# A change to a kernel

A Trainium2 kernel in raw Bass. Each change is traced through the code before it is run; then its result is given, and at the end why.

## The inputs

From the reference program:

~~~python
kernel_name = 'mk_adaln_d1_jaxref_r4_21b4d1'
~~~

The reference program's inputs, by name, type and shape:

~~~text
L0_attn_x: float32 [1, 4096, 512]
L0_attn_w_qkv: float32 [512, 1536]
L0_attn_w_out: float32 [512, 512]
L0_attn_ln_scale: float32 [32]
L0_attn_ln_bias: float32 [32]
L0_ffn_w_gate: float32 [512, 2048]
L0_ffn_w_up: float32 [512, 2048]
L0_ffn_w_down: float32 [2048, 512]
L0_c: float32 [1, 512]
L0_wmod: float32 [512, 3072]
~~~

## The kernel

This version passes the check below. Parts that the changes do not touch are left out, as marked.

~~~python
from contextlib import ExitStack
import numpy as np
import concourse.bass as bass
from concourse import mybir
# ... lines 5 to 13 stand in the diff
H = 16
D = E // H
INNER = 2048
KT = E // P
NB = N // P
CHUNK = 512
NCH = N // CHUNK
BPC = CHUNK // P
HPG = P // D
NG = H // HPG
EPS = 1e-5
START = 1
ROPE_BASE = 10000.0
def setup_phase(nc, keep, ins):
    with ExitStack() as ctx:
        sb = lambda name, shape, dt=F32: ctx.enter_context(nc.sbuf_tensor(name, shape, dt))
        sem = lambda name: ctx.enter_context(nc.semaphore(name))
        ident, gate_a, gate_b, cols = keep["ident"], keep["gate_a"], keep["gate_b"], keep["cols"]
        c_col = sb("c_col", [P, KT])
        silu_c = sb("silu_c", [P, KT])
        silu_wide = sb("silu_wide", [P, KT, P])
        wmod = sb("wmod", [P, KT, 6 * E])
        mod = sb("mod", [P, 6, E])
        gate_abs = sb("gate_abs", [P, 2, E])
        gate_neg = sb("gate_neg", [P, 2, E])
        gate_sign = sb("gate_sign", [P, 2, E])
        picked = sb("picked", [P, 4 * KT, P])
        mod_ps = [ctx.enter_context(nc.psum_tensor(f"mod_ps{s}", [P, E], F32)) for s in range(6)]
# ... lines 42 to 54 left out
        def _(sp):
            sp.dma_start(c_col[:, :], ins["c"].rearrange("o (k p) -> p (o k)", p=P), allow_slow_non_contiguous=True).then_inc(c_loaded, 16)
            for s in range(6):
                sp.dma_start(wmod[:, :, s * E:(s + 1) * E], wmod_v[:, :, s * E:(s + 1) * E]).then_inc(wmod_loaded[s], 16)
            for h in range(HPG):
                sp.dma_start(keep["qk_scale"][h * D:(h + 1) * D, :], ins["ln_scale"].unsqueeze(1)).then_inc(cols_loaded, 16)
                sp.dma_start(keep["qk_bias"][h * D:(h + 1) * D, :], ins["ln_bias"].unsqueeze(1)).then_inc(cols_loaded, 16)
# ... lines 62 to 80 left out
        def _(pe):
            pe.wait_ge(wide_done, 1)
            for s in range(6):
                pe.wait_ge(wmod_loaded[s], 16)
                for k in range(KT):
                    mm = pe.matmul(mod_ps[s][:, :], silu_wide[:, k, :], wmod[:, k, s * E:(s + 1) * E],
# ... lines 87 to 89 left out
        def _(dve):
# ... lines 91 to 98 left out
            steps = 0
# ... lines 100 to 110 left out
def projection_phase(nc, keep, ins, qk_scr, v_scr):
    with ExitStack() as ctx:
        sb = lambda name, shape, dt=F32: ctx.enter_context(nc.sbuf_tensor(name, shape, dt))
        pb = lambda name, shape: ctx.enter_context(nc.psum_tensor(name, shape, F32))
        sem = lambda name: ctx.enter_context(nc.semaphore(name))
        ident, cols, eps = keep["ident"], keep["cols"], keep["eps"]
# ... lines 117 to 120 left out
        x_in = [sb(f"x_in{i}", [P, E]) for i in range(2)]
# ... lines 122 to 126 left out
        xn = [sb(f"xn{i}", [P, E]) for i in range(2)]
        hT = [sb(f"hT{i}", [P, KT, P]) for i in range(2)]
# ... lines 129 to 148 left out
        x_loaded = [sem(f"x_loaded{i}") for i in range(2)]
# ... lines 150 to 154 left out
        xn_ready = sem("xn_ready")
        xT_ready = sem("xT_ready")
        hT_ready = sem("hT_ready")
# ... lines 158 to 170 left out
        turned = sem("turned")
# ... lines 172 to 177 left out
        x_v = ins["x"].rearrange("o (t p) e -> (o t) p e", p=P)
# ... lines 179 to 184 left out
        def steps(eng, step):
# ... lines 186 to 192 left out
        def wait(eng, s, value):
            if not isinstance(value, int) or value > 0:
                eng.wait_ge(s, value)
        def dmas(t, par):
            return (t - par) * 8
# ... lines 198 to 226 left out
        def _(pe):
            def step(s, par):
                if live(s + 1):
# ... lines 230 to 232 left out
                    for k in range(KT):
                        mm = pe.transpose(xT_ps[:, k, :], xn[1 - par][:, k * P:(k + 1) * P], ident[:, :])
                    mm.then_inc(xT_ready, 1)
                if live(s - 3):
# ... lines 237 to 239 left out
                    for c in range(QK // P):
                        mm = pe.transpose(qkT_ps[:, c * P:(c + 1) * P], qkn[:, c * HPG:(c + 1) * HPG, :], ident[:, :])
                    mm.then_inc(turned, 1)
                if live(s):
# ... lines 244 to 247 left out
                    for c in range(2):
                        for k in range(KT):
                            mm = pe.matmul(qk_ps[par][:, c * H:(c + 1) * H, :], hT[par][:, k, :],
# ... lines 251 to 253 left out
                    for k in range(KT):
                        mm = pe.matmul(v_ps[:, :], hT[par][:, k, :], wqkv[:, k, 2 * E:3 * E],
# ... lines 256 to 330 left out
        def _(act):
            def step(s, par):
                odd = 1 - par
                if live(s - 2):
# ... lines 335 to 337 left out
                    act.activation(csq[:, :, :], cent[par][:, :, :], ACT.Square).then_inc(csq_ready, 1)
                if live(s - 3):
                    t = s - 3
                    wait(act, turned, t + 1)
                    wait(act, round_ready, t)
                    wait(act, rest_ready, t)
                    act.activation(qkT[:, :], qkT_ps[:, :], ACT.Identity, bias=keep["qk_bias"][:, :],
                                   scale=keep["qk_scale"][:, :]).then_inc(qkT_ready, 1)
                if live(s - 1):
                    t = s - 1
                    wait(act, v_summed, t + 1)
                    wait(act, v_stored[odd], dmas(t, odd))
                    act.activation(v_out[odd][:, :], v_ps[:, :], ACT.Copy).then_inc(v_ready, 1)
                if live(s - 2):
                    t = s - 2
                    wait(act, hvar_ready, t + 1)
                    act.activation(hstd[:, :], hvar[:, :], ACT.Sqrt, bias=eps[:, :], scale=1.0 / D).then_inc(hstd_ready, 1)
                if live(s + 2):
                    t = s + 2
                    wait(act, xstat_done, t * 2 + 2)
                    act.activation(x_std[:, :], x_mv[:, 1:2], ACT.Sqrt, bias=eps[:, :]).then_inc(xstd_done, 1)
            steps(act, step)
        @block.gpsimd
        def _(pool):
            def step(s, par):
                odd = 1 - par
                if live(s - 1):
# ... lines 365 to 368 left out
                    pool.tensor_tensor(rot[:, :, :], rot_cos[:, :, :], rot_sin[:, :, :], ALU.add).then_inc(rot_ready, 1)
                if live(s - 3):
                    t = s - 3
                    wait(pool, round_ready, t + 1)
                    wait(pool, rest_stored[odd], dmas(t, odd))
                    pool.tensor_tensor(qk_rest[odd][:, :, :].rearrange("p c n -> p (c n)"), qkT[:, :],
                                       qk_round[odd][:, :, :].rearrange("p c n -> p (c n)").bitcast(F32),
                                       ALU.subtract).then_inc(rest_ready, 1)
                if live(s - 1):
                    t = s - 1
                    wait(pool, hmean_ready, t + 1)
                    wait(pool, qkn_ready, t - 1)
                    wait(pool, csq_ready, t - 1)
# ... lines 382 to 388 stand in the diff
        QBUF, SQBUF, POWBUF, LAG = 4, 3, 5, 3
        PAIR = 2
        HALVES = HPG // PAIR
        k_stack = sb("k_stack", [P, HPG, N], F32R)
        v_grp = sb("v_grp", [P, NB, P])
        q_stack = [sb(f"q_stack{i}", [P, HPG, CHUNK], F32R) for i in range(QBUF)]
        squares = [sb(f"squares{i}", [P, PAIR, CHUNK]) for i in range(SQBUF)]
        powers = [sb(f"powers{i}", [P, PAIR, CHUNK]) for i in range(POWBUF)]
# ... lines 397 to 402 stand in the diff
        k_loaded = [sem(f"k_loaded{c}") for c in range(NCH)]
        q_loaded = [sem(f"q_loaded{i}") for i in range(QBUF)]
        kv_free = sem("kv_free")
        q_free = sem("q_free")
# ... lines 407 to 409 left out
        masked_ready = sem("masked_ready")
        select_open = sem("select_open")
        powers_ready = sem("powers_ready")
        powers_used = sem("powers_used")
# ... lines 414 to 419 stand in the diff
        chunk_end = [max(u for u, x in enumerate(half_steps) if x[0] == j) for j in range(NCH)]
        last_use = {max(u for u, x in enumerate(half_steps) if x[1] == BPC * c + BPC - 1): c for c in range(NCH)}
        def first_query(u):
            j, i, _ = half_steps[u]
            return max(0, i - BPC * j) * P
        k_src = qk_scr[:, E:2 * E, :].rearrange("a (g h d) n -> a g d h n", g=NG, h=HPG)
# ... lines 426 to 431 stand in the diff
        block = ctx.enter_context(nc.Block())
        @block.sync
        def _(sp):
            with sp.Fori(0, NG) as g:
                for c in range(NCH):
                    sp.wait_ge(kv_free, g * NCH + (c + 1))
                    for a, part in enumerate(K_PARTS):
                        sp.dma_start(k_stack[a * D:(a + 1) * D, :, c * CHUNK:(c + 1) * CHUNK].bitcast(F32),
                                     k_src[part, g, :, :, c * CHUNK:(c + 1) * CHUNK]).then_inc(k_loaded[c], 16)
                    sp.dma_start(v_grp[:, c * BPC:(c + 1) * BPC, :],
                                 v_src[g, :, c * BPC:(c + 1) * BPC, :]).then_inc(k_loaded[c], 16)
                    sp.wait_ge(ones_ready, 1)
                    sp.wait_ge(q_free, g * NCH + (c + 1))
# ... lines 445 to 450 stand in the diff
            pe.sem_inc(kv_free, NCH)
            pe.sem_inc(q_free, QBUF)
            pe.wait_ge(ones_ready, 1)
            def scores(g, u):
                j, i, half = half_steps[u]
                n0 = first_query(u)
                if i == 0 and half == 0:
                    pe.wait_ge(q_loaded[j % QBUF], (g * (NCH // QBUF) + (j // QBUF + 1)) * (16 * len(Q_PARTS)))
                if i == BPC * j and half == 0:
                    pe.wait_ge(k_loaded[j], (g + 1) * (16 * KV_DMAS))
                pe.wait_ge(squares_ready, g * U + max(u - 1, 0) + START)
                for h in range(PAIR):
                    hh = half * PAIR + h
                    mm = pe.matmul(score_ps[u % 2][:, h, n0:], k_stack[:, hh, i * P:(i + 1) * P],
                                   q_stack[j % QBUF][:, hh, n0:], start=True, stop=True)
                mm.then_inc(scores_ready, 1)
            def weigh(g, st):
                j, i, _ = half_steps[HALVES * st]
                n0 = first_query(HALVES * st)
                first, last = i == 0, i == BPC * (j + 1) - 1
                if first:
                    pe.wait_ge(att_ready, g * NCH + max(j - 1, 0) + START)
                for half in range(HALVES):
                    u = HALVES * st + half
                    pe.wait_ge(powers_ready, g * U + (u + 1) + START)
                    for h in range(PAIR):
                        hh = half * PAIR + h
                        mm = pe.matmul(num_ps[j % 2][hh * D:(hh + 1) * D, n0:], v_grp[:, i, hh * D:(hh + 1) * D],
                                       powers[u % POWBUF][:, h, n0:], start=first, stop=last)
                if HALVES * st + 1 in last_use:
                    mm.then_inc(kv_free, 1)
                for half in range(HALVES):
                    u = HALVES * st + half
                    for h in range(PAIR):
                        hh = half * PAIR + h
                        mm = pe.matmul(den_ps[j % 2][hh * D:(hh + 1) * D, n0:], ones[:, :],
                                       powers[u % POWBUF][:, h, n0:], start=first, stop=last)
                        if h == 0 and u in chunk_end:
                            mm.then_inc(q_free, 1)
                    mm.then_inc(powers_used, 1)
            with pe.Fori(0, NG) as g:
# ... lines 492 to 498 left out
        def _(act):
            act.sem_inc(squares_ready, START)
            with act.Fori(0, NG) as g:
                for u in range(U):
                    n0 = first_query(u)
                    act.wait_ge(scores_ready, g * U + (u + 1))
                    act.wait_ge(powers_ready, g * U + max(u - SQBUF + 1, 0) + START)
                    act.activation(squares[u % SQBUF][:, :, n0:], score_ps[u % 2][:, :, n0:], ACT.Square).then_inc(squares_ready, 1)
        @block.gpsimd
        def _(pool):
            with pool.Fori(0, NG) as g:
                for n, u in enumerate(diagonals):
                    n0 = first_query(u)
                    pool.wait_ge(squares_ready, g * U + (u + 1) + START)
                    pool.sem_inc(select_open, 1)
                    corner = squares[u % SQBUF][:, :, n0:n0 + P]
                    pool.affine_select(out=corner, in_=corner, compare_op=ALU.is_ge, fill=0.0, base=0,
                                       pattern=[[0, PAIR], [1, P]], channel_multiplier=-1).then_inc(masked_ready, 1)
                    if u in chunk_end:
# ... lines 518 to 523 stand in the diff
        def _(dve):
            dve.sem_inc(powers_ready, START)
            dve.sem_inc(att_ready, START)
            dve.memset(ones[:, :], 1.0).then_inc(ones_ready, 1)
            def normalise(g, j):
                dve.wait_ge(powers_used, g * U + (chunk_end[j] + 1) + START)
                dve.reciprocal(inv_den[:, :], den_ps[j % 2][:, :]).then_inc(inverse_ready, 1)
                dve.wait_ge(inverse_ready, g * NCH + (j + 1))
                if j >= 2:
                    dve.wait_ge(att_stored[j % 2], (g * (NCH // 2) + j // 2) * 16)
                dve.tensor_tensor(att[j % 2][:, :], num_ps[j % 2][:, :], inv_den[:, :], ALU.mult).then_inc(att_ready, 1)
            with dve.Fori(0, NG) as g:
                for u in range(U):
                    j, i, half = half_steps[u]
                    n0 = first_query(u)
                    if u in diagonals:
                        dve.wait_ge(masked_ready, g * len(diagonals) + (diagonals.index(u) + 1))
                    else:
                        dve.wait_ge(squares_ready, g * U + (u + 1) + START)
                    dve.wait_ge(powers_used, g * U + max(u - POWBUF + 1, 0) + START)
                    sq = squares[u % SQBUF][:, :, n0:]
# ... lines 545 to 592 stand in the diff
        norm_open = sem("norm_open")
        std_ready = sem("std_ready")
# ... lines 595 to 600 stand in the diff
        hid_ready = sem("hid_ready")
        size_ready = sem("size_ready")
# ... lines 603 to 783 stand in the diff
    att_scr = nc.dram_tensor("att_scr", [E, N], F32).ap()
    with ExitStack() as ctx:
        sb = lambda name, shape: ctx.enter_context(nc.sbuf_tensor(name, shape, F32))
        keep = {
            "ident": sb("ident", [P, P]),
            "gate_a": sb("gate_a", [P, E]),
            "gate_b": sb("gate_b", [P, E]),
            "cols": sb("cols", [P, 4, KT]),
# ... lines 792 to 801 stand in the diff
    "ln_bias": "L0_attn_ln_bias", "w_gate": "L0_ffn_w_gate", "w_up": "L0_ffn_w_up", "w_down": "L0_ffn_w_down",
    "c": "L0_c", "wmod": "L0_wmod",
}
def rope_table():
    inv_freq = np.float32(1.0) / np.power(np.float32(ROPE_BASE), np.arange(0, D, 2, dtype=np.float32) / np.float32(D))
# ... lines 807 to 810 left out
def kernel(**inputs):
# ... lines 812 to 816 left out
    ins = {name[3:]: nc.dram_tensor(name, a.shape, mybir.dt.from_np(a.dtype), kind="ExternalInput").ap()
           for name, a in arrays.items()}
    out = nc.dram_tensor("out", (1, N, E), F32, kind="ExternalOutput").ap()
    adaln_kernel(nc, ins, out)
    r = _run(nc, [arrays], core_ids=[0])
    return r.results[0]["out"]
~~~

## The check

Each version is built for the chip and then run in the instruction-level simulator with its race detector on. The run must end, and the outputs must be finite and agree with the reference within bounds. A version can fail by a data race, a semaphore race, a deadlock, NaN or inf, wrong values, a read of memory that it has not written, or a refusal by the build. The simulator fills memory that was never written with NaN and refuses most reads of bytes that still belong to an earlier tile. The race detector takes semaphore waits and drains, with what follows from them, as order. Queue order serves between TensorE's matmuls and transposes, except in the row-tile case below; on another engine it does not order a compute instruction's write after an earlier compute instruction's read, whatever the distance. It also counts as data races, when nothing orders them, two engines on one PSUM bank and 32-partition quadrant, reads included; two matmuls from different row tiles of one tiling mode into one bank and quadrant; and two Pool instructions in which different Q7 cores both read or both write the same 16 partitions, the cores being counted from each operand's start partition. A wait on an engine's compute instruction covers its earlier compute instructions. Most reads of SBUF or PSUM bytes last written under another tensor's name are refused, padding included.

## Change 1, to the kernel above

~~~diff
--- before.py
+++ after.py
@@ -5,9 +5,12 @@
 F32 = mybir.dt.float32
 F32R = mybir.dt.float32r
 BF16 = mybir.dt.bfloat16
+F16 = mybir.dt.float16
+I32 = mybir.dt.int32
 ALU = mybir.AluOpType
 ACT = mybir.ActivationFunctionType
 AX = mybir.AxisListType
+RMAX = bass.bass_isa.ReduceOp.max
 P = 128
 N = 4096
 E = 512
@@ -382,7 +385,7 @@
                     pool.tensor_tensor(cent[odd][:, :, :], rot[:, :, :],
                                        hmean[:, :].unsqueeze(2).broadcast_to([P, QKH, D]), ALU.subtract).then_inc(cent_ready, 1)
             steps(pool, step)
-def attention_phase(nc, keep, qk_scr, v_scr, att_scr):
+def attention_phase(nc, keep, ins, qk_scr, v_scr, att_scr):
     with ExitStack() as ctx:
         sb = lambda name, shape, dt=F32: ctx.enter_context(nc.sbuf_tensor(name, shape, dt))
         sem = lambda name: ctx.enter_context(nc.semaphore(name))
@@ -397,6 +400,9 @@
         ones = sb("ones", [P, D])
         inv_den = sb("inv_den", [P, CHUNK])
         att = [sb(f"att{i}", [P, CHUNK]) for i in range(2)]
+        weights = [sb(f"weights{t}", [P, KT, E]) for t in range(3)]
+        quarter_max = sb("quarter_max", [P, 3, NG])
+        own_max = sb("own_max", [P, 6])
         score_ps = [ctx.enter_context(nc.psum_tensor(f"score_ps{i}", [P, PAIR, CHUNK], F32)) for i in range(2)]
         num_ps = [ctx.enter_context(nc.psum_tensor(f"num_ps{i}", [P, CHUNK], F32)) for i in range(2)]
         den_ps = [ctx.enter_context(nc.psum_tensor(f"den_ps{i}", [P, CHUNK], F32)) for i in range(2)]
@@ -414,6 +420,10 @@
         inverse_ready = sem("inverse_ready")
         att_ready = sem("att_ready")
         att_stored = [sem(f"att_stored{i}") for i in range(2)]
+        weights_loaded = [sem(f"weights_loaded{t}") for t in range(3)]
+        surveyed = sem("surveyed")
+        own_ready = sem("own_ready")
+        sizes_ready = sem("sizes_ready")
         half_steps = [(j, i, half) for j in range(NCH) for i in range(BPC * (j + 1)) for half in range(HALVES)]
         U = len(half_steps)
         diagonals = [u for u, (j, i, half) in enumerate(half_steps) if i >= BPC * j]
@@ -426,6 +436,9 @@
         q_src = qk_scr[:, 0:E, :].rearrange("a (g h d) n -> a g d h n", g=NG, h=HPG)
         v_src = v_scr.rearrange("(t p) (g e) -> g p t e", p=P, g=NG)
         att_dst = att_scr.rearrange("(g p) n -> g p n", g=NG)
+        quarters = [ins[w].rearrange("(k p) (g n) -> g p k n", p=P, g=NG) for w in ("w_gate", "w_up")]
+        quarters.append(ins["w_down"].rearrange("(g k p) n -> g p k n", p=P, g=NG))
+        SURVEY_AT = (120, 160, 200)
         Q_PARTS = (0, 0, 1, 1)
         K_PARTS = (0, 1, 0, 1)
         KV_DMAS = len(K_PARTS) + 1
@@ -445,6 +458,8 @@
                     for a, part in enumerate(Q_PARTS):
                         sp.dma_start(q_stack[c % QBUF][a * D:(a + 1) * D, :, :].bitcast(F32),
                                      q_src[part, g, :, :, c * CHUNK:(c + 1) * CHUNK]).then_inc(q_loaded[c % QBUF], 16)
+                for t in range(3):
+                    sp.dma_start(weights[t][:, :, :], quarters[t][g]).then_inc(weights_loaded[t], 16)
         @block.tensor
         def _(pe):
             pe.sem_inc(powers_used, START)
@@ -518,6 +533,8 @@
                         j = half_steps[u][0]
                         pool.wait_ge(att_ready, g * NCH + (j + 1) + START)
                         pool.dma_start(att_dst[g, :, j * CHUNK:(j + 1) * CHUNK], att[j % 2][:, :]).then_inc(att_stored[j % 2], 16)
+            pool.wait_ge(own_ready, 6)
+            pool.partition_all_reduce(keep["sizes"][:, :], own_max[:, :], channels=P, reduce_op=RMAX).then_inc(sizes_ready, 1)
             for i in range(2):
                 pool.wait_ge(att_stored[i], NG * NCH // 2 * 16)
         @block.vector
@@ -545,48 +562,75 @@
                     dve.tensor_tensor(powers[u % POWBUF][:, :, n0:], sq, sq, ALU.mult).then_inc(powers_ready, 1)
                     if u - LAG - 1 in chunk_end:
                         normalise(g, half_steps[u - LAG - 1][0])
+                    if u in SURVEY_AT:
+                        t = SURVEY_AT.index(u)
+                        dve.wait_ge(weights_loaded[t], (g + 1) * 16)
+                        dve.tensor_reduce(quarter_max[:, t, bass.ts(g, 1)], weights[t][:, :, :], axis=AX.XY, op=ALU.max,
+                                          apply_absolute_value=True).then_inc(surveyed, 1)
                 normalise(g, NCH - 1)
                 for i in range(2):
                     dve.wait_ge(att_stored[i], (g + 1) * (NCH // 2 * 16))
+            dve.wait_ge(surveyed, 3 * NG)
+            for t in range(3):
+                dve.tensor_reduce(own_max[:, t:t + 1], quarter_max[:, t, :], axis=AX.X, op=ALU.max).then_inc(own_ready, 1)
+            for t, src in ((3, keep["cols"][:, 3, :]), (4, keep["cols"][:, 2, :]), (5, keep["gate_b"][:, :])):
+                dve.tensor_reduce(own_max[:, t:t + 1], src, axis=AX.X, op=ALU.max, apply_absolute_value=True).then_inc(own_ready, 1)
 def mlp_phase(nc, keep, ins, att_scr, out):
     with ExitStack() as ctx:
         sb = lambda name, shape, dt=F32: ctx.enter_context(nc.sbuf_tensor(name, shape, dt))
         sem = lambda name: ctx.enter_context(nc.semaphore(name))
-        ident, cols, eps = keep["ident"], keep["cols"], keep["eps"]
+        ident, cols, eps, sizes = keep["ident"], keep["cols"], keep["eps"], keep["sizes"]
         PL = 4
         IC = INNER // (PL * P)
         KI = INNER // P
+        PARTS = 2
+        PRODUCTS = ((0, 0), (0, 1), (1, 0))
+        PPC = IC * PL
+        TINY = 2.0 ** -30
+        EXPONENT = 0x7F800000
         w_out = sb("w_out", [P, KT, E])
-        w_gate = sb("w_gate", [P, KT, INNER])
-        w_up = sb("w_up", [P, KT, INNER])
-        w_down = sb("w_down", [P, KI, E])
-        att = sb("att_in", [P, NG, CHUNK])
-        x_in = sb("xr_in", [P, BPC, E])
-        x_mid = sb("x_mid", [P, BPC, E])
+        w_gate = sb("w_gate", [P, PARTS, KT, IC, PL, P], F16)
+        w_up = sb("w_up", [P, PARTS, KT, IC, PL, P], F16)
+        w_down = sb("w_down", [P, PARTS, KI, E], F16)
+        staged = [sb(f"staged{i}", [P, KT, PL * P]) for i in range(2)]
+        feed = sb("feed", [P, NG * CHUNK])
+        att = feed[:, :].rearrange("p (g n) -> p g n", g=NG)
+        xn = feed[:, :].rearrange("p (b e) -> p b e", b=BPC)
+        x_mid = [sb(f"x_mid{i}", [P, BPC, E]) for i in range(2)]
         stats = sb("stats", [P, BPC, 6])
         mv = sb("mv", [P, BPC, 2])
         std = sb("std", [P, BPC])
         rstd = sb("rstd", [P, BPC])
-        xn = sb("xn_mid", [P, BPC, E])
-        hT = sb("hT_mid", [P, KT, CHUNK])
+        turned = sb("turned", [P, CHUNK])
+        hT = [sb(f"hT_mid{i}", [P, PARTS, KT, CHUNK], F16) for i in range(2)]
         silu = [sb(f"silu{i}", [P, CHUNK]) for i in range(2)]
         hid = sb("hid", [P, PL, CHUNK])
         size = sb("size", [P, PL, CHUNK])
         above1 = sb("above1", [P, 3, CHUNK], BF16)
         above2 = sb("above2", [P, 2, CHUNK], BF16)
         above3 = sb("above3", [P, CHUNK], BF16)
-        part = sb("part", [P, PL, CHUNK], BF16)
         score = sb("score", [P, PL, CHUNK], BF16)
-        kept = [sb(f"kept{i}", [P, PL, CHUNK]) for i in range(2)]
+        kept = sb("kept", [P, PARTS, PL, CHUNK], F16)
+        bound = sb("bound", [P, 4])
+        power = sb("power", [P, 4])
+        inverse = sb("inverse", [P, 4])
+        scale = sb("scale", [P, 4])
+        root = sb("root", [P, 2])
+        kept_scale = sb("kept_scale", [P, 1])
+        unscale = sb("unscale", [P, 3])
+        shift_b = sb("shift_b", [P, KT])
+        scale_b = sb("scale_b", [P, KT])
         ring = [ctx.enter_context(nc.psum_tensor(f"ring{i}", [P, E], F32)) for i in range(4)]
         y_ps = [ctx.enter_context(nc.psum_tensor(f"y_ps{i}", [P, E], F32)) for i in range(BPC)]
         w_out_loaded = sem("w_out_loaded")
-        w_in_loaded = sem("w_in_loaded")
-        w_down_loaded = sem("w_down_loaded")
         w_out_gated = sem("w_out_gated")
-        w_down_gated = sem("w_down_gated")
+        staged_loaded = [sem(f"staged_loaded{i}") for i in range(2)]
+        down_gated = sem("down_gated")
+        w_high = sem("w_high")
+        w_rest = sem("w_rest")
+        scale_step = sem("scale_step")
         att_loaded = sem("att_loaded")
-        x_loaded = sem("xr_loaded")
+        x_loaded = [sem(f"xr_loaded{i}") for i in range(2)]
         projected = sem("projected")
         mid_ready = sem("mid_ready")
         stat_step = sem("stat_step")
@@ -595,6 +639,8 @@
         rstd_ready = sem("rstd_ready")
         xn_ready = sem("xnm_ready")
         xT_ready = sem("xTm_ready")
+        turned_ready = sem("turned_ready")
+        high_ready = sem("high_ready")
         hT_ready = sem("hTm_ready")
         pair_ready = sem("pair_ready")
         silu_ready = sem("silu_ready")
@@ -603,181 +649,322 @@
         above_ready = sem("above_ready")
         part_ready = sem("part_ready")
         score_ready = sem("score_ready")
+        select_ready = sem("select_ready")
+        kept_high = sem("kept_high")
         kept_ready = sem("kept_ready")
-        kept_used = sem("kept_used")
+        down_done = sem("down_done")
         y_ready = sem("y_ready")
         out_ready = sem("out_ready")
-        out_stored = sem("out_stored")
+        out_stored = [sem(f"out_stored{i}") for i in range(2)]
         x_v = ins["x"].rearrange("o (c b p) e -> (o c) p b e", p=P, b=BPC)
         out_v = out.rearrange("o (c b p) e -> (o c) p b e", p=P, b=BPC)
         att_v = att_scr.rearrange("(g p) (c n) -> c p g n", p=P, n=CHUNK)
+        gate_v = ins["w_gate"].rearrange("(k p) (i n) -> i p k n", p=P, i=IC)
+        up_v = ins["w_up"].rearrange("(k p) (i n) -> i p k n", p=P, i=IC)
         down_v = ins["w_down"].rearrange("(i p a) e -> i p a e", p=P, a=PL)
-        gate_v = w_gate[:, :, :].rearrange("p k (i c a) -> p k i a c", c=P, a=PL)
-        up_v = w_up[:, :, :].rearrange("p k (i c a) -> p k i a c", c=P, a=PL)
+        STAGES = [("gate", 0), ("up", 0)]
+        for i in range(IC):
+            STAGES += ([("gate", i + 1), ("up", i + 1)] if i + 1 < IC else []) + [("down", i)]
+        SRC = {"gate": gate_v, "up": up_v, "down": down_v}
+        def staged_at(kind, i):
+            return STAGES.index((kind, i))
+        def chunks(eng, chunk):
+            chunk(0, 0)
+            with eng.Fori(0, (NCH - 2) // 2) as i:
+                for b in range(2):
+                    chunk(i * 2 + (1 + b), 1 - b)
+            chunk(NCH - 1, (NCH - 1) % 2)
+        def last(c):
+            return isinstance(c, int) and c == NCH - 1
+        def wait(eng, s, value):
+            if not isinstance(value, int) or value > 0:
+                eng.wait_ge(s, value)
+        def dmas(c, par):
+            return (c - par) * 8
         block = ctx.enter_context(nc.Block())
         @block.sync
         def _(sp):
+            def load(c, par):
+                wait(sp, out_stored[par], dmas(c, par))
+                sp.dma_start(x_mid[par][:, :, :], x_v[c]).then_inc(x_loaded[par], 16)
+                wait(sp, xT_ready, c * KT)
+                sp.dma_start(att, att_v[c]).then_inc(att_loaded, 16)
             sp.dma_start(w_out[:, :, :], ins["w_out"].rearrange("(k p) e -> p k e", p=P)).then_inc(w_out_loaded, 16)
-            with sp.Fori(0, NCH) as c:
-                sp.wait_ge(projected, c * BPC + START)
-                sp.dma_start(att[:, :, :], att_v[c]).then_inc(att_loaded, 16)
-                sp.wait_ge(mid_ready, c * BPC + START)
-                sp.dma_start(x_in[:, :, :], x_v[c]).then_inc(x_loaded, 16)
+            load(0, 0)
+            def chunk(c, par):
+                if not (isinstance(c, int) and c == 0):
+                    wait(sp, out_ready, c * BPC)
+                    sp.dma_start(out_v[c - 1], x_mid[1 - par][:, :, :]).then_inc(out_stored[1 - par], 16)
+                if not last(c):
+                    load(c + 1, 1 - par)
+            chunks(sp, chunk)
+            sp.wait_ge(out_ready, NCH * BPC)
+            sp.dma_start(out_v[NCH - 1], x_mid[(NCH - 1) % 2][:, :, :]).then_inc(out_stored[(NCH - 1) % 2], 16)
+            for par in range(2):
+                sp.wait_ge(out_stored[par], NCH // 2 * 16)
         @block.gpsimd
         def _(pool):
-            for k in range(KT):
-                pool.dma_start(w_gate[:, k, :], ins["w_gate"][k * P:(k + 1) * P, :]).then_inc(w_in_loaded, 16)
-                pool.dma_start(w_up[:, k, :], ins["w_up"][k * P:(k + 1) * P, :]).then_inc(w_in_loaded, 16)
-            for i in range(IC):
-                pool.dma_start(w_down[:, i * PL:(i + 1) * PL, :], down_v[i]).then_inc(w_down_loaded, 16)
-            with pool.Fori(0, NCH) as c:
-                pool.wait_ge(out_ready, c * BPC + BPC + START)
-                pool.dma_start(out_v[c], x_mid[:, :, :]).then_inc(out_stored, 16)
-            pool.wait_ge(out_stored, NCH * 16)
+            for n, (kind, i) in enumerate(STAGES):
+                if n >= 2:
+                    pool.wait_ge(w_high, n - 1)
+                    pool.wait_ge(w_rest, n - 1)
+                pool.dma_start(staged[n % 2][:, :, :], SRC[kind][i]).then_inc(staged_loaded[n % 2], 16)
         @block.tensor
         def _(pe):
-            for counted in (projected, kept_used, y_ready):
-                pe.sem_inc(counted, START)
-            pe.wait_ge(w_out_gated, 1)
             def project(c):
-                pe.wait_ge(att_loaded, (c + 1) * 16)
+                wait(pe, att_loaded, (c + 1) * 16)
                 for b in range(BPC):
-                    if b == 0:
-                        pe.wait_ge(hid_ready, c * (IC * PL) + START)
+                    if b % 2 == 0:
+                        wait(pe, hid_ready, (c - 1) * PPC + (2 * PL + 1 + b // 2))
                     for k in range(NG):
                         mm = pe.matmul(ring[b][:, :], att[:, k, b * P:(b + 1) * P], w_out[:, k, :],
                                        start=(k == 0), stop=(k == NG - 1))
                     mm.then_inc(projected, 1)
             def turn(c):
+                wait(pe, xn_ready, c * BPC + BPC)
                 for k in range(KT):
-                    pe.wait_ge(xn_ready, c * BPC + BPC)
+                    if k % 2 == 0:
+                        wait(pe, hid_ready, (c - 1) * PPC + (3 * PL + 1 + k // 2))
                     for b in range(BPC):
                         mm = pe.transpose(ring[k][:, b * P:(b + 1) * P], xn[:, b, k * P:(k + 1) * P], ident[:, :])
                     mm.then_inc(xT_ready, 1)
-            def gate_up(c, i):
-                for a in range(PL):
-                    n = i * PL + a
-                    pe.wait_ge(hid_ready, c * (IC * PL) + max(n - 1, 0) + START)
-                    if n < 2:
-                        pe.wait_ge(hT_ready, (c + 1) * KT)
-                    for w, bank in ((gate_v, ring[2 * (n % 2)]), (up_v, ring[2 * (n % 2) + 1])):
-                        for k in range(KT):
-                            mm = pe.matmul(bank[:, :], w[:, k, i, a, :], hT[:, k, :], start=(k == 0), stop=(k == KT - 1))
-                    mm.then_inc(pair_ready, 1)
+            def gate_up(c, par, n):
+                i, a = n // PL, n % PL
+                if isinstance(c, int) and c == 0 and a == 0:
+                    pe.wait_ge(w_rest, staged_at("up", i) + 1)
+                    pe.wait_ge(w_high, staged_at("up", i) + 1)
+                if n < 2:
+                    wait(pe, hT_ready, (c + 1) * KT)
+                elif n in (2 * PL + 2, 2 * PL + 3) and not last(c):
+                    wait(pe, mid_ready, (c + 1) * BPC + 2 * (n - 2 * PL - 1))
+                elif n in (3 * PL + 2, 3 * PL + 3) and not last(c):
+                    wait(pe, turned_ready, (c + 1) * KT + 2 * (n - 3 * PL - 1))
+                else:
+                    wait(pe, hid_ready, c * PPC + (n - 1))
+                for w, bank in ((w_gate, ring[2 * (n % 2)]), (w_up, ring[2 * (n % 2) + 1])):
+                    for k in range(KT):
+                        for m, (wp, hp) in enumerate(PRODUCTS):
+                            mm = pe.matmul(bank[:, :], w[:, wp, k, i, a, :], hT[par][:, hp, k, :],
+                                           start=(k == 0 and m == 0), stop=(k == KT - 1 and m == 2))
+                mm.then_inc(pair_ready, 1)
             def down(c, i):
-                pe.wait_ge(kept_ready, c * IC + (i + 1) + START)
+                if isinstance(c, int) and c == 0:
+                    pe.wait_ge(w_rest, staged_at("down", i) + 1)
+                    pe.wait_ge(w_high, staged_at("down", i) + 1)
+                wait(pe, kept_ready, c * IC + (i + 1))
                 if i == 0:
-                    pe.wait_ge(out_ready, c * BPC + START)
+                    wait(pe, out_ready, c * BPC)
                 for b in range(BPC):
                     for a in range(PL):
-                        mm = pe.matmul(y_ps[b][:, :], kept[i % 2][:, a, b * P:(b + 1) * P], w_down[:, i * PL + a, :],
-                                       start=(i == 0 and a == 0), stop=(i == IC - 1 and a == PL - 1))
-                    if i == IC - 1:
+                        for m, (kp, wp) in enumerate(PRODUCTS):
+                            mm = pe.matmul(y_ps[b][:, :], kept[:, kp, a, b * P:(b + 1) * P],
+                                           w_down[:, wp, i * PL + a, :], start=(i == 0 and a == 0 and m == 0),
+                                           stop=(i == IC - 1 and a == PL - 1 and m == 2))
+                    if b < BPC - 1:
+                        if i == IC - 1:
+                            mm.then_inc(y_ready, 1)
+                    elif i < IC - 1:
+                        mm.then_inc(down_done, 1)
+                    else:
                         mm.then_inc(y_ready, 1)
-                    elif b == BPC - 1:
-                        mm.then_inc(kept_used, 1)
-            with pe.Fori(0, NCH) as c:
-                project(c)
-                turn(c)
-                pe.wait_ge(w_in_loaded, 2 * KT * 16)
-                pe.wait_ge(w_down_gated, KI)
-                gate_up(c, 0)
-                for i in range(1, IC):
-                    gate_up(c, i)
-                    down(c, i - 1)
-                down(c, IC - 1)
+            pe.wait_ge(w_out_gated, 1)
+            project(0)
+            turn(0)
+            def chunk(c, par):
+                for i in range(IC):
+                    gate_up(c, par, i * PL)
+                    gate_up(c, par, i * PL + 1)
+                    if i > 0:
+                        down(c, i - 1)
+                    elif not (isinstance(c, int) and c == 0):
+                        down(c - 1, IC - 1)
+                    if i == 2 and not last(c):
+                        project(c + 1)
+                    if i == 3 and not last(c):
+                        turn(c + 1)
+                    gate_up(c, par, i * PL + 2)
+                    gate_up(c, par, i * PL + 3)
+            chunks(pe, chunk)
+            down(NCH - 1, IC - 1)
         @block.scalar
         def _(act):
-            with act.Fori(0, NCH) as c:
-                act.wait_ge(stat_step, c * (2 * BPC) + 2 * BPC)
+            def high(n):
+                kind, i = STAGES[n]
+                if kind == "down":
+                    act.wait_ge(down_gated, i + 1)
+                    act.activation(w_down[:, 0, i * PL:(i + 1) * PL, :], staged[n % 2][:, :, :], ACT.Copy).then_inc(w_high, 1)
+                    return
+                act.wait_ge(staged_loaded[n % 2], (n // 2 + 1) * 16)
+                act.wait_ge(scale_step, SCALE_STEPS)
+                w, which = (w_gate, 0) if kind == "gate" else (w_up, 1)
+                for k in range(KT):
+                    op = act.activation(w[:, 0, k, i, :, :], staged[n % 2][:, k, :].rearrange("p (c a) -> p a c", a=PL),
+                                        ACT.Identity, bias=0.0, scale=scale[:, which:which + 1])
+                op.then_inc(w_high, 1)
+            def deviation(c):
+                wait(act, stat_step, c * (2 * BPC) + 2 * BPC)
                 act.activation(std[:, :], mv[:, :, 1], ACT.Sqrt, bias=eps[:, :]).then_inc(std_ready, 1)
+            def absolute(c, m):
+                wait(act, hid_ready, c * PPC + (m + 1))
+                if m % PL == 0:
+                    wait(act, above_ready, (c * IC + m // PL) * 3)
+                act.activation(size[:, m % PL, :], hid[:, m % PL, :], ACT.Abs).then_inc(size_ready, 1)
+            SCALE_STEPS = 13
+            deviation(0)
+            high(0)
+            high(1)
+            def chunk(c, par):
                 for i in range(IC):
                     for a in range(PL):
                         n = i * PL + a
-                        act.wait_ge(pair_ready, c * (IC * PL) + (n + 1))
-                        act.wait_ge(hid_ready, c * (IC * PL) + max(n - 1, 0) + START)
-                        act.activation(silu[n % 2][:, :], ring[2 * (n % 2)][:, :], ACT.Silu).then_inc(silu_ready, 1)
-                        if n > 0:
-                            m = n - 1
-                            act.wait_ge(hid_ready, c * (IC * PL) + (m + 1) + START)
-                            if m % PL == 0:
-                                act.wait_ge(above_ready, (c * IC + m // PL) * 3 + START)
-                            act.activation(size[:, m % PL, :], hid[:, m % PL, :], ACT.Abs).then_inc(size_ready, 1)
-                m = IC * PL - 1
-                act.wait_ge(hid_ready, (c + 1) * (IC * PL) + START)
-                act.activation(size[:, m % PL, :], hid[:, m % PL, :], ACT.Abs).then_inc(size_ready, 1)
+                        if a == 2 and isinstance(c, int) and c == 0:
+                            for kind, ii in ([("gate", i + 1), ("up", i + 1)] if i + 1 < IC else []) + [("down", i)]:
+                                high(staged_at(kind, ii))
+                        if a == 2 and i == 2 and not last(c):
+                            deviation(c + 1)
+                        wait(act, pair_ready, c * PPC + (n + 1))
+                        wait(act, hid_ready, c * PPC + (n - 1))
+                        act.activation(silu[n % 2][:, :], ring[2 * (n % 2)][:, :], ACT.Silu,
+                                       scale=unscale[:, 0:1]).then_inc(silu_ready, 1)
+                        if a > 0:
+                            absolute(c, n - 1)
+                    absolute(c, i * PL + PL - 1)
+            chunks(act, chunk)
         @block.vector
         def _(dve):
-            for counted in (mid_ready, hid_ready, above_ready, kept_ready, out_ready):
-                dve.sem_inc(counted, START)
+            steps = [0]
+            def chained(op):
+                steps[0] += 1
+                op.then_inc(scale_step, 1)
+                dve.wait_ge(scale_step, steps[0])
             dve.wait_ge(w_out_loaded, 16)
             for k in range(KT):
                 op = dve.tensor_tensor(w_out[:, k, :], w_out[:, k, :], keep["gate_a"][:, :], ALU.mult)
             op.then_inc(w_out_gated, 1)
-            dve.wait_ge(w_down_loaded, IC * 16)
-            for k in range(KI):
-                dve.tensor_tensor(w_down[:, k, :], w_down[:, k, :], keep["gate_b"][:, :], ALU.mult).then_inc(w_down_gated, 1)
-            def norm(c):
-                dve.wait_ge(x_loaded, (c + 1) * 16)
+            ROOT_E = float(E) ** 0.5
+            chained(dve.tensor_copy(bound[:, 0:2], sizes[:, 0:2]))
+            chained(dve.tensor_tensor(bound[:, 2:3], sizes[:, 2:3], sizes[:, 5:6], ALU.mult))
+            chained(dve.tensor_tensor(bound[:, 3:4], sizes[:, 3:4], sizes[:, 4:5], ALU.add))
+            chained(dve.tensor_scalar(bound[:, 3:4], bound[:, 3:4], ROOT_E * 1.01, None, ALU.mult))
+            chained(dve.tensor_scalar(bound[:, :], bound[:, :], TINY, None, ALU.max))
+            chained(dve.tensor_scalar(power[:, :].bitcast(I32), bound[:, :].bitcast(I32), EXPONENT, None, ALU.bitwise_and))
+            chained(dve.reciprocal(inverse[:, :], power[:, :]))
+            chained(dve.tensor_scalar(scale[:, 0:4], inverse[:, 0:4], 2.0 ** 13, None, ALU.mult))
+            chained(dve.tensor_scalar(root[:, :], inverse[:, 0:2], inverse[:, 3:4], 2.0, ALU.mult, ALU.mult))
+            chained(dve.tensor_tensor(kept_scale[:, :], root[:, 0:1], root[:, 1:2], ALU.mult))
+            chained(dve.reciprocal(unscale[:, 2:3], kept_scale[:, :]))
+            chained(dve.tensor_scalar(unscale[:, 0:2], power[:, 0:2], power[:, 3:4], 2.0 ** -26, ALU.mult, ALU.mult))
+            chained(dve.tensor_scalar(unscale[:, 2:3], unscale[:, 2:3], power[:, 2:3], 2.0 ** -13, ALU.mult, ALU.mult))
+            dve.tensor_scalar(unscale[:, 1:2], unscale[:, 1:2], kept_scale[:, :], None, ALU.mult).then_inc(scale_step, 1)
+            dve.tensor_scalar(shift_b[:, :], cols[:, 2, :], scale[:, 3:4], None, ALU.mult).then_inc(scale_step, 1)
+            dve.tensor_scalar(scale_b[:, :], cols[:, 3, :], scale[:, 3:4], None, ALU.mult).then_inc(scale_step, 1)
+            steps[0] += 3
+            def rest(n):
+                kind, i = STAGES[n]
+                dve.wait_ge(staged_loaded[n % 2], (n // 2 + 1) * 16)
+                if kind == "down":
+                    for a in range(PL):
+                        op = dve.scalar_tensor_tensor(out=staged[n % 2][:, a, :], in0=staged[n % 2][:, a, :], scalar=scale[:, 2:3],
+                                                      in1=keep["gate_b"][:, :], op0=ALU.mult, op1=ALU.mult)
+                    op.then_inc(down_gated, 1)
+                    dve.wait_ge(w_high, n + 1)
+                    dve.tensor_tensor(w_down[:, 1, i * PL:(i + 1) * PL, :], staged[n % 2][:, :, :],
+                                      w_down[:, 0, i * PL:(i + 1) * PL, :], ALU.subtract).then_inc(w_rest, 1)
+                    return
+                w, which = (w_gate, 0) if kind == "gate" else (w_up, 1)
+                dve.wait_ge(w_high, n + 1)
+                for k in range(KT):
+                    op = dve.scalar_tensor_tensor(out=w[:, 1, k, i, :, :], in0=staged[n % 2][:, k, :].rearrange("p (c a) -> p a c", a=PL),
+                                                  scalar=scale[:, which:which + 1], in1=w[:, 0, k, i, :, :],
+                                                  op0=ALU.mult, op1=ALU.subtract)
+                op.then_inc(w_rest, 1)
+            def norm(c, par):
+                wait(dve, x_loaded[par], dmas(c, par) + 16)
                 for b in range(BPC):
-                    dve.wait_ge(projected, c * BPC + (b + 1) + START)
-                    dve.tensor_tensor(x_mid[:, b, :], ring[b][:, :], x_in[:, b, :], ALU.add).then_inc(mid_ready, 1)
-                    dve.wait_ge(mid_ready, c * BPC + (b + 1) + START)
-                    dve.bn_stats(stats[:, b, :], x_mid[:, b, :]).then_inc(stat_step, 1)
-                dve.wait_ge(stat_step, c * (2 * BPC) + BPC)
+                    wait(dve, projected, c * BPC + (b + 1))
+                    dve.tensor_tensor(x_mid[par][:, b, :], ring[b][:, :], x_mid[par][:, b, :], ALU.add).then_inc(mid_ready, 1)
+                    wait(dve, mid_ready, c * BPC + (b + 1))
+                    dve.bn_stats(stats[:, b, :], x_mid[par][:, b, :]).then_inc(stat_step, 1)
+                wait(dve, stat_step, c * (2 * BPC) + BPC)
                 dve.sem_inc(norm_open, 1)
                 for b in range(BPC):
                     dve.bn_aggr(mv[:, b, :], stats[:, b, :]).then_inc(stat_step, 1)
-                dve.wait_ge(std_ready, c + 1)
+                wait(dve, std_ready, c + 1)
                 dve.reciprocal(rstd[:, :], std[:, :]).then_inc(rstd_ready, 1)
-                dve.wait_ge(rstd_ready, c + 1)
+                wait(dve, rstd_ready, c + 1)
                 for b in range(BPC):
-                    dve.tensor_scalar(xn[:, b, :], x_mid[:, b, :], mv[:, b, 0:1], rstd[:, b:b + 1],
+                    dve.tensor_scalar(xn[:, b, :], x_mid[par][:, b, :], mv[:, b, 0:1], rstd[:, b:b + 1],
                                       ALU.subtract, ALU.mult).then_inc(xn_ready, 1)
+            def modulate(c, par):
                 for k in range(KT):
-                    dve.wait_ge(xT_ready, c * KT + (k + 1))
-                    dve.tensor_scalar(hT[:, k, :], ring[k][:, :], cols[:, 3, k:k + 1], cols[:, 2, k:k + 1],
-                                      ALU.mult, ALU.add).then_inc(hT_ready, 1)
-            def hidden(c, i):
-                dve.wait_ge(kept_ready, c * IC + i + START)
-                for a in range(PL):
-                    n = i * PL + a
-                    dve.wait_ge(silu_ready, c * (IC * PL) + (n + 1))
-                    dve.tensor_tensor(hid[:, a, :], ring[2 * (n % 2) + 1][:, :], silu[n % 2][:, :], ALU.mult).then_inc(hid_ready, 1)
+                    wait(dve, xT_ready, c * KT + (k + 1))
+                    wait(dve, hT_ready, c * KT + k)
+                    dve.tensor_scalar(turned[:, :], ring[k][:, :], scale_b[:, k:k + 1], shift_b[:, k:k + 1],
+                                      ALU.mult, ALU.add).then_inc(turned_ready, 1)
+                    wait(dve, turned_ready, c * KT + (k + 1))
+                    dve.tensor_copy(hT[par][:, 0, k, :], turned[:, :]).then_inc(high_ready, 1)
+                    wait(dve, high_ready, c * KT + (k + 1))
+                    dve.tensor_tensor(hT[par][:, 1, k, :], turned[:, :], hT[par][:, 0, k, :], ALU.subtract).then_inc(hT_ready, 1)
+            def hidden(c, n):
+                if n % PL == 0:
+                    wait(dve, kept_ready, c * IC + n // PL)
+                wait(dve, silu_ready, c * PPC + (n + 1))
+                dve.scalar_tensor_tensor(out=hid[:, n % PL, :], in0=ring[2 * (n % 2) + 1][:, :], scalar=unscale[:, 1:2],
+                                         in1=silu[n % 2][:, :], op0=ALU.mult, op1=ALU.mult).then_inc(hid_ready, 1)
             def sparsify(c, i):
                 s = c * IC + i
-                dve.wait_ge(size_ready, s * PL + PL)
+                wait(dve, size_ready, s * PL + PL)
                 dve.tensor_tensor(above1[:, :, :], size[:, 0:3, :], size[:, 1:4, :], ALU.is_ge).then_inc(above_ready, 1)
                 dve.tensor_tensor(above2[:, :, :], size[:, 0:2, :], size[:, 2:4, :], ALU.is_ge).then_inc(above_ready, 1)
                 dve.tensor_tensor(above3[:, :], size[:, 0, :], size[:, 3, :], ALU.is_ge).then_inc(above_ready, 1)
-                dve.wait_ge(above_ready, s * 3 + 3 + START)
-                dve.tensor_tensor(part[:, 0, :], above1[:, 0, :], above2[:, 0, :], ALU.add).then_inc(part_ready, 1)
-                dve.tensor_tensor(part[:, 1, :], above1[:, 1, :], above2[:, 1, :], ALU.add).then_inc(part_ready, 1)
-                dve.tensor_tensor(part[:, 2, :], above1[:, 2, :], above2[:, 0, :], ALU.subtract).then_inc(part_ready, 1)
-                dve.tensor_tensor(part[:, 3, :], above1[:, 2, :], above2[:, 1, :], ALU.add).then_inc(part_ready, 1)
-                dve.wait_ge(part_ready, s * 4 + 4)
-                dve.tensor_tensor(score[:, 0, :], part[:, 0, :], above3[:, :], ALU.add).then_inc(score_ready, 1)
-                dve.tensor_tensor(score[:, 1, :], part[:, 1, :], above1[:, 0, :], ALU.subtract).then_inc(score_ready, 1)
-                dve.tensor_tensor(score[:, 2, :], part[:, 2, :], above1[:, 1, :], ALU.subtract).then_inc(score_ready, 1)
-                dve.tensor_tensor(score[:, 3, :], part[:, 3, :], above3[:, :], ALU.add).then_inc(score_ready, 1)
-                dve.wait_ge(score_ready, s * 4 + 4)
-                if i >= 2:
-                    dve.wait_ge(kept_used, c * (IC - 1) + (i - 1) + START)
+                wait(dve, above_ready, s * 3 + 3)
+                dve.tensor_tensor(score[:, 0:2, :], above1[:, 0:2, :], above2[:, 0:2, :], ALU.add).then_inc(part_ready, 1)
+                dve.tensor_tensor(score[:, 2, :], above1[:, 2, :], above2[:, 0, :], ALU.subtract).then_inc(part_ready, 1)
+                dve.tensor_tensor(score[:, 3, :], above1[:, 2, :], above2[:, 1, :], ALU.add).then_inc(part_ready, 1)
+                wait(dve, part_ready, s * 3 + 3)
+                dve.tensor_tensor(score[:, 0, :], score[:, 0, :], above3[:, :], ALU.add).then_inc(score_ready, 1)
+                dve.tensor_tensor(score[:, 1:3, :], score[:, 1:3, :], above1[:, 0:2, :], ALU.subtract).then_inc(score_ready, 1)
+                dve.tensor_tensor(score[:, 3, :], score[:, 3, :], above3[:, :], ALU.add).then_inc(score_ready, 1)
+                wait(dve, score_ready, s * 3 + 3)
+                for a, (test, least) in enumerate(((ALU.is_ge, 2.0), (ALU.is_ge, 1.0), (ALU.is_ge, 0.0), (ALU.is_le, 1.0))):
+                    dve.scalar_tensor_tensor(out=hid[:, a, :], in0=score[:, a, :], scalar=least,
+                                             in1=hid[:, a, :], op0=test, op1=ALU.mult).then_inc(select_ready, 1)
+                wait(dve, select_ready, s * PL + PL)
+                if i > 0:
+                    wait(dve, down_done, c * (IC - 1) + i)
                 else:
-                    dve.wait_ge(y_ready, c * BPC + START)
-                for a, (test, bound) in enumerate(((ALU.is_ge, 2.0), (ALU.is_ge, 1.0), (ALU.is_ge, 0.0), (ALU.is_le, 1.0))):
-                    op = dve.scalar_tensor_tensor(out=kept[i % 2][:, a, :], in0=score[:, a, :], scalar=bound,
-                                                  in1=hid[:, a, :], op0=test, op1=ALU.mult)
-                op.then_inc(kept_ready, 1)
-            with dve.Fori(0, NCH) as c:
-                norm(c)
+                    wait(dve, y_ready, c * BPC)
+                dve.tensor_copy(kept[:, 0, :, :], hid[:, :, :]).then_inc(kept_high, 1)
+                wait(dve, kept_high, s + 1)
+                dve.tensor_tensor(kept[:, 1, :, :], hid[:, :, :], kept[:, 0, :, :], ALU.subtract).then_inc(kept_ready, 1)
+            def add(c, par):
+                for b in range(BPC):
+                    wait(dve, y_ready, c * BPC + (b + 1))
+                    dve.scalar_tensor_tensor(out=x_mid[par][:, b, :], in0=y_ps[b][:, :], scalar=unscale[:, 2:3],
+                                             in1=x_mid[par][:, b, :], op0=ALU.mult, op1=ALU.add).then_inc(out_ready, 1)
+            norm(0, 0)
+            rest(0)
+            dve.wait_ge(scale_step, steps[0])
+            modulate(0, 0)
+            rest(1)
+            def chunk(c, par):
                 for i in range(IC):
-                    hidden(c, i)
+                    hidden(c, i * PL)
+                    hidden(c, i * PL + 1)
+                    if isinstance(c, int) and c == 0:
+                        for kind, ii in ([("gate", i + 1), ("up", i + 1)] if i + 1 < IC else []) + [("down", i)]:
+                            rest(staged_at(kind, ii))
+                    elif i == 0:
+                        add(c - 1, 1 - par)
+                    if i == 2 and not last(c):
+                        norm(c + 1, 1 - par)
+                    if i == 3 and not last(c):
+                        modulate(c + 1, 1 - par)
+                    hidden(c, i * PL + 2)
+                    hidden(c, i * PL + 3)
                     sparsify(c, i)
-                for b in range(BPC):
-                    dve.wait_ge(y_ready, c * BPC + (b + 1) + START)
-                    dve.tensor_tensor(x_mid[:, b, :], x_mid[:, b, :], y_ps[b][:, :], ALU.add).then_inc(out_ready, 1)
-                dve.wait_ge(out_stored, (c + 1) * 16)
+            chunks(dve, chunk)
+            add(NCH - 1, (NCH - 1) % 2)
 def adaln_kernel(nc, ins, out):
     qk_scr = nc.dram_tensor("qk_scr", [2, 2 * E, N], F32).ap()
     v_scr = nc.dram_tensor("v_scr", [N, E], F32).ap()
@@ -792,10 +979,11 @@
             "qk_scale": sb("qk_scale", [P, 1]),
             "qk_bias": sb("qk_bias", [P, 1]),
             "eps": sb("eps", [P, 1]),
+            "sizes": sb("sizes", [P, 6]),
         }
         setup_phase(nc, keep, ins)
         projection_phase(nc, keep, ins, qk_scr, v_scr)
-        attention_phase(nc, keep, qk_scr, v_scr, att_scr)
+        attention_phase(nc, keep, ins, qk_scr, v_scr, att_scr)
         mlp_phase(nc, keep, ins, att_scr, out)
 _INS = {
     "x": "L0_attn_x", "w_qkv": "L0_attn_w_qkv", "w_out": "L0_attn_w_out", "ln_scale": "L0_attn_ln_scale",
~~~

### Trace

1. Hunks in order.
- Constants: F16, I32 and RMAX are added.
- `attention_phase` gains `ins`, buffers `weights[0..2]`, `quarter_max`, `own_max`, and semaphores `weights_loaded[t]`, `surveyed`, `own_ready`, `sizes_ready`. SP loads a quarter of each weight per group.
- DVE surveys it at u = 120, 160, 200. Pool does `partition_all_reduce` into `keep["sizes"]`.
- `mlp_phase` buffers: weights as two F16 parts, `staged[2]`, `feed` shared by `att` and `xn`, `x_mid[2]`, `hT[2]`, one `kept`, and scale columns. PSUM stays `ring[4]` + `y_ps[4]`.
- `mlp_phase` engines: SP double-buffers x and out, and Pool stages weights. PE runs three products per pair and interleaves `down`, `project(c+1)` and `turn(c+1)`. ACT makes the high parts. DVE derives scales, makes rests and interleaves `norm` and `modulate`.
- `keep` gains `sizes` [P, 6].

2. Space in the MLP, bytes per partition. The three F16 weights take 3 × 32768 = 98304, `w_out` 8192, `staged` 16384, `feed` 8192, `x_mid` 16384, `turned` 2048, `hT` 16384, `silu` 4096, `hid` 8192, `size` 8192, the above buffers 3072 + 2048 + 1024, `score` 4096, `kept` 8192. The sum is 204800. `keep` adds 512 + 2048 + 2048 + 64 and four small columns, about 4800, and the small statistics and scale tensors add under 700. That makes about 210300 against about 208 KiB, so it fits. PSUM is 8 banks of 2 KiB, full and not over. Attention: 64 + 16 + 32 + 12 + 20 + 2 + 4 + 24 = 174 KiB, which fits.

3. Can the group-1 load of `weights[t]` overwrite a quarter still being surveyed? Before it, SP waits `kv_free, g * NCH + (c + 1)` with c = 7, value 16 at g = 1. The initial 8 plus group 0's eight increments are needed. The last comes from `weigh` at u = 287, which waited on that step's `powers_ready`. DVE issued those powers after the survey at u = 200, and a wait on an engine's compute instruction covers its earlier compute instructions. Ordered.

4. Can the survey wait deadlock? The load in group 0 needs `q_free` ≥ 8, that is 4 increments after the initial 4; the fourth comes at u = 79. DVE stops only at u = 120, with powers through 120 already issued, so PE can reach 79. No cycle.

5. Maxima: `surveyed` reaches 3·4 = 12 before `quarter_max` is read. `own_ready` reaches 6 before Pool reads `own_max`. `keep["sizes"]` is written before the phase's block ends. No line waits on `sizes_ready`, so its order for the MLP rests on the block boundary, whose emission is not printed.

6. Scales. `chained` is called 13 times, matching `SCALE_STEPS = 13`; three further increments make 16, and DVE waits for `steps[0]` = 16 before `modulate`. With p the power of two under each bound, values scaled by 2^13/p stay below 2^14. The kept product is bounded by 512·16·p0·p1·p3² times 4/(p0·p1·p3²), which is 32768, under fp16's maximum. `unscale` undoes 2^26, then the kept scale and 2^13. The omitted low·low product is about 2^-22 relative. The numbers close.

7. Staging. Pool's load n = 2 into `staged[0]` waits for `w_high` ≥ 1 and `w_rest` ≥ 1, which cover both readers of n = 0. For n = 4 the value is 3, covering n = 2. The down stage rewrites `staged` in place on DVE, then increments `down_gated`, and ACT waits for that. Closed.

8. `feed`. `norm` writes `xn` after all four `projected` counts, so the reads of `att` are over. SP's `load(1, 1)` waits `xT_ready` ≥ 4 before refilling `att`, after every transpose of `xn`. `load(2, 0)` waits `out_stored[0]` ≥ 16 before refilling `x_mid[0]`. Closed.

9. Ring banks inside a chunk. Pair n uses rings 2·(n%2) and 2·(n%2)+1. For n = 2 the wait is `hid_ready, c * PPC + 1`, meaning hidden 0 has read its banks; hidden 0 itself waited for silu 0, so ACT's read is covered. Before `project(c+1)` the waits are c·16 + 9 and + 10, covering pairs 8 and 9. Pairs 10 and 11 wait `mid_ready` + 2 and + 4. `turn(c+1)` waits + 13 and + 14, covering pairs 12 and 13. Pairs 14 and 15 wait `turned_ready` + 2 and + 4. All these close.

10. Ring banks across the chunk boundary. Pair 0 of chunk 1 writes ring 0 and ring 1, last filled by pair 14 of chunk 0. What orders it after their readers? The code is `if n < 2: wait(pe, hT_ready, (c + 1) * KT)`; the `hid_ready` wait sits in the final `else` and is not reached for n = 0. At c = 1 the value is 8. DVE reaches `hT_ready` = 8 at the end of `modulate(1, 1)`. In DVE's chunk 0, i = 3, the order is hidden 12, hidden 13, `rest(staged_at("down", 3))`, `modulate(c + 1, 1 - par)`, hidden 14, hidden 15, sparsify. The eighth `hT_ready` therefore precedes hidden 14 and says nothing about it.

11. Does another PE wait supply the order? PE's tail of chunk 0 is `turn(1)`, `gate_up` 14, `gate_up` 15, with `turned_ready` 6 and 8, also from `modulate(1, 1)`. Chunk 1 then begins with `gate_up` 0 and 1. `down(c - 1, IC - 1)`, whose `kept_ready` wait would cover hidden 14 and 15, comes only after those two pairs. The waits `w_rest` and `w_high` apply only to c = 0. No line closes it.

12. The conflict: ACT's silu 14 reads `ring[0]` after `pair_ready` ≥ 15, and DVE's hidden 14 reads `ring[1]` after `silu_ready` ≥ 15. PE's `start=True` matmul for pair 0 of chunk 1 targets the same banks with no path from either read. Pair 1 does the same to rings 2 and 3 against pair 15. Finishing the 24 matmuls of pair 15 first is only timing. The Trainium skill's PSUM page says the chip does not arbitrate a TensorE write against a ScalarE or VectorE access on one bank and quadrant, and that the guard must be a semaphore. This recurs at each boundary from chunk 0 to 1 onward.

13. Remaining places. `kept` is rewritten after `down_done` c·3 + i, or after `y_ready` c·4 for i = 0; both cover the last `down`. `y_ps` is reused after `out_ready` c·4. `size` is rewritten after `above_ready`, `silu` after hidden n−2, `turned` after `hT_ready`. `hT[par]` is rewritten by `modulate(c+1)` into the other buffer, whose pairs ended a chunk earlier. In chunk 0, ACT's `high` and DVE's `rest` visit stages in the same order, so there is no cycle.

14. Weighing: space, survey, staging and scales close. The unordered reuse of ring banks at the first chunk boundary is present on every schedule, because no semaphore path exists. Its likely report is a data race on `ring` between PE's matmul and ACT's or DVE's read. A build refusal of an unusual operand, such as the cross-partition reduce or the bitwise immediate, remains a smaller possibility.

Verdict before the run: it fails with a data race (chance of passing: 5 in 100).

### Result

The version failed with a data race.

~~~text
PsumBankConflict: PSUM bank conflict (core 0): PE WRITE(ring0) and the earlier Activation READ(ring0) both use PSUM bank 0, partitions 0-31, and nothing orders them: the earlier instruction is Activation instruction #1389 and engine PE is only synchronized with Activation instructions through #1388.
Prior Instruction I-11131 : ACT Activation wait:S[hid_ready]>=13 out=[dt.float32@silu0_set:[[512, 128], [1, 512]]] in=[dt.float32@ring0_set:[[512, 128], [1, 512]], 0, dt.float32@unscale_set:[[3, 128], [1, 1]], 0] func=ActivationFunctionType.Silu  update:S[silu_ready]++1
Current Instruction I-8983 :  PE Matmult wait:S[hTm_ready]>=R[PE_tmp_8980] out=[dt.float32@ring0_set:[[512, 128], [1, 512]]] in=[dt.float16@hT_mid1_set:[[4096, 128], [1, 512]], dt.float16@w_gate_set:[[16384, 128], [1, 128]]] start_tensor_calc=True stop_tensor_calc=False tile_size=(128, 128) tile_position=(0, 0) 
~~~

## Trying a fix

Steps 10 to 12 found this fault. The message's PE write to `ring0`, instruction I-8983 with its wait on `hTm_ready` and input `hT_mid1`, is pair 0 of chunk 1. The Activation read, #1389, is silu 14; PE is synchronized only through #1388. Pairs 0 and 1 both need a `hid_ready` wait.

~~~diff
--- before.py
+++ after.py
@@ -736,4 +736,5 @@
                 if n < 2:
                     wait(pe, hT_ready, (c + 1) * KT)
+                    wait(pe, hid_ready, c * PPC + (n - 1))
                 elif n in (2 * PL + 2, 2 * PL + 3) and not last(c):
                     wait(pe, mid_ready, (c + 1) * BPC + 2 * (n - 2 * PL - 1))
~~~

Pair 0 now waits for hidden 14 of the previous chunk, count c·16 − 1, and pair 1 for hidden 15, count c·16. Each hidden waited for its silu, so both readers of each bank pair are covered. At c = 0 the values are −1 and 0 and no wait is emitted. No cycle arises, since pairs 14 and 15 are already issued and both hiddens precede the last sparsify. The remaining risk is an error hidden later, chiefly in output accuracy. Chance of passing: 88 in 100.

The patched version passed the check.

The pass confirms that the missing `hid_ready` wait was the fault and that no second fault lay behind it in this check; the patched version was not run on a chip. The patch cures it, for pair 0 and pair 1 alike. Only the unsafe overlap of those pairs with the previous chunk's last reads is given up. From chunk 1 on, the new wait also implies the `hT_ready` wait, which chunk 0 still needs.

## Why change 1 failed

The deciding rule comes from the check and the Trainium skill's PSUM page: accesses by two engines to one bank and quadrant must be ordered, by semaphore waits and drains, with what follows from them. Before the change, `gate_up` waited for `hid_ready` at `c * (IC * PL) + max(n - 1, 0) + START` on every pair, which at n = 0 covered all hiddens of the previous chunk. That page says the chip does not arbitrate and colliding reads mostly return wrong data, so a chip can be harmed too if timing lets them overlap.

The trace in hindsight. Steps 10, 11 and 12 hold and decided the case. Step 5 left the order for `sizes` to a block boundary whose emission is not printed, and the check reported nothing there. The patched version passed with one line added. That settles, for the build and simulator, step 14's doubt about the cross-partition reduce and the bitwise immediate, and it agrees with the closures on space, scales, staging and survey. It settles nothing about the chip.

To carry over. When a loop is software-pipelined and a wait becomes one arm of an `if`/`elif`, check for each arm, across the iteration boundary too, that the remaining wait, or an earlier wait on the same engine, still covers the last readers of the PSUM bank or other buffer about to be overwritten.
